# A change to a kernel

A Trainium2 kernel in raw Bass. Each change is traced through the code before it is run; then its result is given, and at the end why.

## The inputs

The reference program's inputs, by name, type and shape:

~~~text
x: float32 [3125, 32]
src: int32 [100000]
dst: int32 [100000]
edge_attr_4: float32 [100000, 4]
edge_weight: float32 [100000]
L2_gnn_conv_w: float32 [3, 8, 32, 32]
L2_gnn_conv_b: float32 [3, 8, 32]
L2_gnn_wc: float32 [3, 3, 32]
L2_gnn_bg: float32 [3, 4, 32]
L3_gnn_W1: float32 [64, 64]
L3_gnn_b1: float32 [64]
L3_gnn_W2: float32 [64, 128]
L3_gnn_b2: float32 [128]
L3_gnn_W3: float32 [128, 64]
L3_gnn_b3: float32 [64]
L3_gnn_W4: float32 [64, 32]
L3_gnn_b4: float32 [32]
~~~

## The kernel

This version passes the check below. Parts that the changes do not touch are left out, as marked.

~~~python
from contextlib import ExitStack, contextmanager
import concourse.bass as bass
from concourse import mybir
F32, I32, U32, BF16 = mybir.dt.float32, mybir.dt.int32, mybir.dt.uint32, mybir.dt.bfloat16
I16, U8 = mybir.dt.int16, mybir.dt.uint8
ALU, ACT, AX = mybir.AluOpType, mybir.ActivationFunctionType, mybir.AxisListType
N, E, D = 3125, 100000, 32
P = 128
HI = -(-N // P)
NPAD = HI * P
RUN = -(-(N + E) // P)
DMA_TILES, HOT_TILES = 21, 16
CT = DMA_TILES + HOT_TILES
SETS = (DMA_TILES, DMA_TILES, DMA_TILES - HOT_TILES)
CHUNKS = -(-(RUN + 1) // CT)
COLS = CHUNKS * CT
HOT = HOT_TILES * P
BANK = 512
# ... lines 19 to 22 left out
SPLIT = 3 * D
# ... lines 24 to 33 left out
DST_BLOCKS = 5
DST_GROUPS = HI // DST_BLOCKS
DST_NODES = DST_BLOCKS * P
BUCKETS = DST_GROUPS * HI
FILLS = BUCKETS + 3 * DST_GROUPS
TILE, QUADS, STEPS1 = BANK, 4, 58
SUBS = TILE // P
TILES = QUADS * STEPS1
SLOTS = TILES * TILE
PER = SLOTS // P
CHUNK = QUADS * TILE
FILLER = BUCKETS * P + KEY_BIAS
TABLE_BLOCKS = HI
BLOCK_BITS, BLOCK_BYTES = 5, 4 * D * 2
GROUP_BIT = SUBS * BLOCK_BITS
assert HI % DST_BLOCKS == 0 and E + BUCKETS * (P - 1) + DST_GROUPS * (TILE - P) <= SLOTS
assert EF + FILLS <= SORT and FILLER < 16256
def expected_step(i):
    first, last = (b * (E // BUCKETS + P // 2) // TILE for b in (i, i + 1))
# ... lines 53 to 59 left out
ONE_SHARE, TWO_SHARES, MLP_SHARE = (SETS[1], CT), (SETS[2], CT), (SETS[1], SETS[1] + BANK // P)
def dma_columns(k, share):
    first, end = share
    if k < CHUNKS - 1:
        return [t for t in range(CT) if not first <= t < end]
    return [t for t in range(LAST_TILES) if not first <= t < min(end, LAST_HOT_END)]
def program(nc, x, src, dst, edge_weight, conv_w, conv_b, wc, bg, W1, b1, W2, b2, W3, b3, W4, b4, out):
    ctx = ExitStack()
    keys_dram = nc.dram_tensor("keys_dram", [2, P, SORT], I32, kind="Internal").ap()
    sorted_dram = nc.dram_tensor("sorted_dram", [2, P * SORT], I32, kind="Internal").ap()
# ... lines 70 to 75 stand in the diff
    step_dst_dram = nc.dram_tensor("step_dst_dram", [STEPS1, QUADS, TILE], I16, kind="Internal").ap()
    step_src_dram = nc.dram_tensor("step_src_dram", [STEPS1, QUADS, TILE], I16, kind="Internal").ap()
    def by_step(rows):
        return rows.rearrange("(q k s) -> k q s", q=QUADS, k=STEPS1)
    def step_row(rows, k):
# ... lines 81 to 83 left out
    edges_dram = [nc.dram_tensor(f"edges_dram{o}", [E + 1, 2], I32, kind="Internal").ap() for o in range(2)]
    table_dram = nc.dram_tensor("table_dram", [NPAD, D], F32, kind="Internal").ap()
    scan_dram = nc.dram_tensor("scan_dram", [P * COLS, D], F32, kind="Internal").ap()
    scan_rows = scan_dram.rearrange("(p t) c -> p t c", p=P)
    hot_index_dram = nc.dram_tensor("hot_index_dram", [len(SETS), CHUNKS * HOT_TILES, P], I16, kind="Internal").ap()
    table_nodes = table_dram.rearrange("(h p) c -> p h c", p=P)
    @contextmanager
    def phase(*names):
        with ExitStack() as own:
# ... lines 93 to 96 left out
            first = nums[0]
            for num, after in zip(nums, nums[1:] + [None]):
                if after != num + 1:
                    nc.gpsimd.dma_reset(range(first, num + 1))
                    nc.all_engine_barrier(sems_to_clear=range(first, num + 1))
                    first = after
    def chain(engine, sem):
        count = [0]
        def link(instruction):
            count[0] += 1
            instruction.then_inc(sem, 1)
            engine.wait_ge(sem, count[0])
        return link
    with ctx:
        def sb(name, shape, dt=F32, stack=ctx):
            return stack.enter_context(nc.sbuf_tensor(name, shape, dt))
# ... lines 113 to 121 left out
        tile_info = sb("tile_info", [1, TILES], I32)
        group_base = sb("group_base", [P, PER])
        crossing = sb("crossing", [P, QUADS - 1, HI])
        weight = sb("weight", [P, COLS])
        real = sb("real", [P, COLS])
        degree = sb("degree", [P, HI])
        inv_root = sb("inv_root", [P, HI])
        state = sb("state", [P, HI, D])
        rows = sb("rows", [P, HI, D])
        ends = sb("ends", [P, HI, D])
        spare = sb("spare", [P, HI, D])
        parts = sb("parts", [P, TABLE_BLOCKS, 4, D], BF16)
# ... lines 134 to 136 left out
        identity = sb("identity", [P, P])
        sum_parts = sb("sum_parts", [SPLIT, D], BF16)
        minus_parts = sb("minus_parts", [SPLIT, D], BF16)
        def split_rows(link, of, cols=slice(0, HI)):
# ... lines 141 to 257 left out
            turned = own.enter_context(nc.psum_tensor("turned", [P, SORT], F32))
            with phase("iota_done", "vec") as (block, iota_done, vec):
                @block.gpsimd
                def _(pool):
                    pool.iota(bit[:, :], [[0, LOG_N - LOG_F]], base=0, channel_multiplier=1).then_inc(iota_done, 1)
# ... lines 263 to 335 left out
                def _(sp):
                    sort_sync(sp, 1, sort_in, turn_ready, keys_out)
                @block.tensor
                def _(pe):
                    sort_tensor(pe, turn_ready, turned_done, copied)
                @block.scalar
                def _(act):
                    sort_scalar(act, turned_done, copied)
                @block.vector
                def _(dve):
                    sort_vector(dve, chain(dve, vec), sort_in, turn_ready, copied)
# ... lines 347 to 360 left out
            base = sb("base", [P, BUCKETS + 1], F32, own)
# ... lines 362 to 378 left out
            tmp = sb("tmp", [P, COLS], F32, own)
# ... lines 380 to 405 left out
            first = sb("first", [P, 1], F32, own)
# ... lines 407 to 409 left out
            sums = own.enter_context(nc.psum_tensor("sums", [P, BANK], F32))
# ... lines 411 to 498 left out
                def _(act):
                    sort_scalar(act, turned_done, copied)
                    act.wait_ge(root_ready, 1)
                    act.activation(stat[:, 2, :], stat[:, 1, :], ACT.Sqrt).then_inc(root_done, 1)
# ... lines 503 to 719 left out
        index_rows = hot_space = hot = act_hot = far = moved = None
# ... lines 721 to 732 left out
        BY_SRC, BY_DST = 0, 1
# ... lines 734 to 751 left out
        def root(act, norm_ready, norm_root, count):
            act.wait_ge(norm_ready, count)
            act.activation(stat[:, 2, :], stat[:, 1, :], ACT.Sqrt).then_inc(norm_root, 1)
# ... lines 755 to 763 left out
        def gather_chunks(pool, o, chunk_in, used, share):
            for k in range(CHUNKS):
                gather_chunk(pool, o, k, chunk_in, used, share)
            for i in range(2):
                pool.wait_ge(chunk_in[i], dmas_until(CHUNKS - 2 + i, share))
# ... lines 769 to 799 left out
        def hot_index_of(s, c):
            return hot_index_dram[s, c * HOT_TILES:(c + 1) * HOT_TILES, :].rearrange("i p -> (i p)").partition_broadcast(P)
# ... lines 802 to 808 left out
        def load_first_index(sp, s, index_rows, hot_index_in, hot_ready, act_hot_ready):
            sp.wait_ge(hot_ready, CHUNKS * len(DVE_BLOCKS))
            sp.wait_ge(act_hot_ready, CHUNKS * len(ACT_BLOCKS))
            sp.dma_start(index_rows[0][:, :], hot_index_of(s, 0)).then_inc(hot_index_in[0], 16)
# ... lines 813 to 886 left out
        def store_chunk(sp, k, staged_ready, stored):
            sp.wait_ge(staged_ready, k + 1)
            sp.dma_start(scan_rows[:, k * CT:(k + 1) * CT, :], staged[k % 2][:, :, :]).then_inc(stored[k % 2], 16)
        def turn_last(pe, turned, last_ready, last_turned, joined_ready):
            pe.wait_ge(last_ready, 1)
            nc.tensor.transpose(turned[0:D, 0:P], last_row[:, :], identity[:, :]).then_inc(last_turned, 1)
            pe.wait_ge(joined_ready, 1)
            nc.tensor.transpose(turned[:, P:P + D], last_t[:, 0:P], identity[0:D, 0:D]).then_inc(last_turned, 1)
        def join_runs(dve, link, o, op, turned, last_turned, joined_ready):
            V = nc.vector
            link(V.memset(last_t[:, 0:1], 0.0))
            dve.wait_ge(last_turned, 1)
            link(V.tensor_tensor_scan(last_t[:, 1:P + 1], whole[o][:, :], turned[0:D, 0:P], 0.0, ALU.mult, op))
            V.drain().then_inc(joined_ready, 1)
        def fix_ends(dve, link, op, turned, last_turned, fix_in, fix_ready):
            dve.wait_ge(last_turned, 2)
            dve.wait_ge(fix_in, 16)
            link(nc.vector.tensor_tensor(fix[:, :], fix[:, :], turned[:, P:P + D], op))
            nc.vector.drain().then_inc(fix_ready, 1)
# ... lines 906 to 934 left out
        def scan_value(dve, link, k, o, op, staged_ready, result_ready):
            carry(link, k, value, result[(k - 1) % 2])
            if k >= 2:
                dve.wait_ge(staged_ready, k - 1)
            link(nc.vector.tensor_tensor_scan(flat(result[k % 2]), inside_of(o, k), flat(value), 0.0, ALU.mult, op))
            nc.vector.drain().then_inc(result_ready, 1)
        def keep_last(link, last_ready):
            link(nc.vector.tensor_copy(last_row[:, :], result[(CHUNKS - 1) % 2][:, :, 1 + LAST]))
            nc.vector.drain().then_inc(last_ready, 1)
        def wait_rows(dve, k, chunk_in, share, row_ready, shares=1):
            dve.wait_ge(chunk_in[k % 2], dmas_until(k, share))
            dve.wait_ge(row_ready, (k + 1) * shares)
        COMMON = ("chunk_in0", "chunk_in1", "used", "vec", "result_ready", "staged_ready", "stored0", "stored1",
                  "last_ready", "last_turned", "joined_ready", "fix_in", "fix_ready", "ends_in",
                  "rows_ready", "table_in", "norm_ready", "norm_root")
        HOTS_ = ("hot_index_in0", "hot_index_in1", "hot_ready", "hot_used", "far_ready", "act_hot_ready", "act_hot_used",
                 "acc_done", "acc_moved", "sum_done", "row_ready")
        FIRST_PART, SECOND_PART = range(0, 16), range(16, len(DVE_BLOCKS))
        def sum_chunk(dve, link, k, factor, chunk_in, row_ready, used, share=ONE_SHARE, shares=1):
# ... lines 954 to 991 left out
                    def _(pe):
                        multiply_hot(pe, SHARES, hot, act_hot, acc, moved, summed, hot_ready, hot_used, act_hot_ready, act_hot_used, acc_done, acc_moved, sum_done, row_ready)
                        turn_last(pe, acc[0], last_ready, last_turned, joined_ready)
                    @block.scalar
                    def _(act):
                        scalar_chunks(act, SHARES, index_rows, far, act_hot, hot_index_in, far_ready, act_hot_ready, act_hot_used, acc, moved, summed,
                                      acc_done, acc_moved, sum_done, used, row_ready, result_ready, stored, staged_ready)
                        root(act, norm_ready, norm_root, 1)
# ... lines 1000 to 1021 left out
        with ExitStack() as own:
# ... lines 1023 to 1034 left out
            acc = [own.enter_context(nc.psum_tensor(f"acc1_{i}", [P, 2 * TILE], F32)) for i in range(3)]
            rise = [own.enter_context(nc.psum_tensor(f"rise{i}", [P, TILE], F32)) for i in range(2)]
            with ExitStack() as early:
                slot_dst = sb("slot_dst", [P, PER], I16, early)
                slot_weight = sb("slot_weight", [P, PER], F32, early)
                tmp = sb("tmp1", [P, PER], F32, early)
                with phase("vec", "root_ready", "root_done", "slots_ready", "slots_out", "src_in0", "src_in1", "made", "made_out0", "made_out1", "made_out2") as (
# ... lines 1042 to 1044 left out
                    def _(pool):
                        pool.iota(pick[:, 0, :], [[0, P]], base=0, channel_multiplier=1,
                                  allow_small_or_imprecise_dtypes=True).then_inc(root_ready, 1)
                    @block.sync
                    def _(sp):
                        for k in range(STEPS1 + 2):
                            if k < STEPS1:
                                if k >= 2:
                                    sp.wait_ge(made, k - 1)
                                sp.dma_start(index_rows[k % 2][:, :], step_row(step_src_dram, k)).then_inc(src_in[k % 2], 16)
                            if k >= 2:
                                c = k - 2
                                sp.wait_ge(made, c + 1)
                                sp.dma_start(source_dram[c], source[c % 3][:, :]).then_inc(made_out[c % 3], 16)
                        sp.wait_ge(slots_ready, 2)
                        sp.dma_start(slot_dst_dram.rearrange("(p t) -> p t", p=P), slot_dst[:, :]).then_inc(slots_out, 16)
# ... lines 1061 to 1067 stand in the diff
                    def _(act):
                        act.wait_ge(root_ready, 2)
                        act.activation(slot_weight[:, :], slot_weight[:, :], ACT.Sqrt).then_inc(root_done, 1)
                    @block.vector
                    def _(dve):
# ... lines 1073 to 1075 left out
                        link(V.tensor_tensor(slot_dst[:, :], tmp[:, :], group_base[:, :], ALU.subtract))
                        V.drain().then_inc(slots_ready, 1)
                        w_got = got_src[:, :, 1].bitcast(F32)
                        link(V.tensor_scalar(tmp[:, :], w_got, 0.0, None, ALU.is_gt))
                        link(V.tensor_scalar(slot_weight[:, :], w_got, 1e-30, None, ALU.max))
# ... lines 1081 to 1086 stand in the diff
                                at = float(q * D + D - 1)
                                link(V.tensor_scalar(pick[:, q, :], pick[:, 0, :], at, None, ALU.is_equal))
                        for k in range(STEPS1):
                            dve.wait_ge(src_in[k % 2], 16 * (k // 2 + 1))
                            if k >= 3:
                                dve.wait_ge(made_out[k % 3], 16 * (k // 3))
                            V.tensor_scalar(source[k % 3][:, :], index_rows[k % 2][:, :], node_f[:, 0:1],
                                            None, ALU.is_equal).then_inc(made, 1)
            GROUPS = 5
            GROUP = HI // GROUPS
            AHEAD = 2
            def load_index(sp, k, index_in):
                sp.dma_start(index_rows[k % 3][:, :], step_row(step_dst_dram, k % STEPS1)).then_inc(index_in[k % 3], 16)
            def index_loads(k):
                return len([j for j in range(AHEAD, k + 1) if j % 3 == k % 3])
            def load_source(sp, k, source_in):
                sp.dma_start(source[k % 3][:, :], source_dram[k]).then_inc(source_in[k % 3], 16)
# ... lines 1104 to 1110 left out
            with phase("index_in0", "index_in1", "index_in2", "source_in0", "source_in1", "factor_in0", "factor_in1", "hot_ready") as (
                    block, index_in0, index_in1, index_in2, source_in0, source_in1, factor_in0, factor_in1, hot_ready):
                index_in = (index_in0, index_in1, index_in2)
# ... lines 1114 to 1123 left out
                def _(dve):
                    for k in range(STEPS1, STEPS1 + AHEAD):
                        dve.wait_ge(index_in[k % 3], 16)
                        for b in range(DST_BLOCKS):
                            make_hot(k, b, hot_ready)
            with nc.Fori(0, 10):
                with phase("vec", "index_in0", "index_in1", "index_in2", "source_in0", "source_in1", "source_in2", "factor_in0", "factor_in1", "factor_in2",
                           "hot_ready", "tile_done", "tile_moved", "sum_done", "risen_ready", "best_ready", "turned_ready",
# ... lines 1132 to 1262 left out
                    def _(dve):
# ... lines 1264 to 1303 left out
                        for q in range(QUADS - 1):
                            to = spare if q else cross_best
# ... lines 1306 to 1309 left out
                        for k in range(STEPS1, STEPS1 + AHEAD):
                            for b in range(DST_BLOCKS):
                                hot_block(k, b)
                        dve.wait_ge(ends_in, 16 * BUCKETS)
                        for g in range(DST_GROUPS):
# ... lines 1315 to 1477 stand in the diff
                root(act, norm_ready, norm_root, 1)
            @block.sync
            def _(sp):
                sp.wait_ge(rows_ready, 1)
                sp.dma_start(table_nodes, state[:, :, :]).then_inc(table_in, 16)
                sp.wait_ge(table_in, 16)
            @block.vector
            def _(dve):
# ... lines 1486 to 1488 left out
                nc.vector.drain().then_inc(rows_ready, 1)
                split_rows(link, state)
        PAIRS = -(-CT // 2)
        STEP = BANK // P
        STEPS = [(i, min(STEP, PAIRS - i)) for i in range(0, PAIRS, STEP)]
        NS = len(STEPS)
        with ExitStack() as own:
# ... lines 1496 to 1503 left out
            message = [sb(f"message{i}", [P, 2 * PAIRS, 2 * D], F32, own) for i in range(2)]
# ... lines 1505 to 1560 left out
                def _(pool):
                    gather_chunks(pool, BY_DST, chunk_in, used, MLP_SHARE)
                    gather_ends(pool, BY_DST, scan_dram, stored, 16 * CHUNKS // 2, fix_in, fix_ready, (ends_in_,))
# ... lines 1564 to 1763 left out
~~~

## The check

Each version is built for the chip and then run in the instruction-level simulator with its race detector on. The run must end, and the outputs must be finite and agree with the reference within bounds. A version can fail by a data race, a semaphore race, a deadlock, NaN or inf, wrong values, a read of memory that it has not written, or a refusal by the build. The simulator fills memory that was never written with NaN and refuses most reads of bytes that still belong to an earlier tile.

## Change 1, to the kernel above

~~~diff
--- before.py
+++ after.py
@@ -70,6 +70,8 @@
     slot_dst_dram = nc.dram_tensor("slot_dst_dram", [SLOTS], I16, kind="Internal").ap()
     slot_src_dram = nc.dram_tensor("slot_src_dram", [SLOTS], I16, kind="Internal").ap()
     slot_weight_dram = nc.dram_tensor("slot_weight_dram", [SLOTS], F32, kind="Internal").ap()
+    slot_raw_dram = nc.dram_tensor("slot_raw_dram", [SLOTS], F32, kind="Internal").ap()
+    root_dram = nc.dram_tensor("root_dram", [NPAD], F32, kind="Internal").ap()
     slot_inside_dram = nc.dram_tensor("slot_inside_dram", [SLOTS], U8, kind="Internal").ap()
     source_dram = nc.dram_tensor("source_dram", [STEPS1, P, CHUNK], BF16, kind="Internal").ap()
     best_dram = nc.dram_tensor("best_dram", [SLOTS + 1, D], F32, kind="Internal").ap()
@@ -1061,7 +1063,9 @@
                         sp.dma_start(slot_weight_dram.rearrange("(p t) -> p t", p=P), slot_weight[:, :]).then_inc(slots_out, 16)
                         sp.wait_ge(slots_out, 32)
                         sp.dma_start(step_dst_dram, by_step(slot_dst_dram)).then_inc(slots_out, 16)
-                        sp.wait_ge(slots_out, 48)
+                        sp.wait_ge(slots_ready, 3)
+                        sp.dma_start(slot_raw_dram.rearrange("(p t) -> p t", p=P), tmp[:, :]).then_inc(slots_out, 16)
+                        sp.wait_ge(slots_out, 64)
                         for i in range(3):
                             sp.wait_ge(made_out[i], 16 * len(range(i, STEPS1, 3)))
                     @block.scalar
@@ -1081,6 +1085,8 @@
                         V.drain().then_inc(root_ready, 1)
                         dve.wait_ge(root_done, 1)
                         link(V.tensor_tensor(slot_weight[:, :], slot_weight[:, :], tmp[:, :], ALU.mult))
+                        V.drain().then_inc(slots_ready, 1)
+                        link(V.tensor_copy(tmp[:, :], w_got))
                         V.drain().then_inc(slots_ready, 1)
                         for q in range(QUADS - 1, -1, -1):
                             if q < QUADS - 1:
@@ -1315,163 +1321,257 @@
                             link(V.tensor_tensor(cross_best[:, :, :], cross_best[:, :, :], group_best[:, g, :, :], ALU.max))
                         link(V.tensor_tensor(rows[:, :, :], rows[:, :, :], cross_best[:, :, :], ALU.add))
                         split_rows(link, rows)
-        with ExitStack() as hots:
-            chunk_buffers(hots, 2)
-            hot_buffers(hots, 2)
-            with phase("vec", "norm_ready", "norm_root", "rows_ready", "table_in", "index_in") as (
-                    block, vec, norm_ready, norm_root, rows_ready, table_in, index_in):
-                @block.scalar
-                def _(act):
-                    root(act, norm_ready, norm_root, 1)
-                @block.sync
-                def _(sp):
-                    sp.dma_start(index_rows[0][:, :], hot_index_of(1, 0)).then_inc(index_in, 16)
-                    sp.wait_ge(index_in, 16)
-                    sp.wait_ge(rows_ready, 1)
-                    sp.dma_start(table_nodes, rows[:, :, :]).then_inc(table_in, 16)
-                    sp.wait_ge(table_in, 16)
-                @block.vector
-                def _(dve):
-                    link = chain(dve, vec)
-                    V = nc.vector
-                    link(V.tensor_tensor(ends[:, :, :], state[:, :, :], rows[:, :, :], ALU.add))
-                    layer_norm(dve, link, norm_ready, norm_root, 1, state[:, :, :], ends[:, :, :])
-                    link(V.tensor_tensor(rows[:, :, :], state[:, :, :], inv_root[:, :].unsqueeze(2).broadcast_to([P, HI, D]), ALU.mult))
-                    V.drain().then_inc(rows_ready, 1)
-                    split_rows(link, rows[:, :, :])
-            GATES = (0, 4, 6)
-            GW = len(GATES) * D
-            with ExitStack() as own:
-                gate_w = sb("gate_w", [D + 1, 3, D], F32, own)
-                bias_in = sb("bias_in", [D + 1, 3, GW], F32, own)
-                peep = sb("peep", [P, D], F32, own)
-                flat_t = hot_space[0:D + 1, 0:2 * NPAD].bitcast(F32)
-                cell = spare
-                gate = hot_space[:, 2 * NPAD:2 * (NPAD + HI * D)].bitcast(F32).rearrange("p (h c) -> p h c", c=D)
-                psum = [own.enter_context(nc.psum_tensor(f"bank{i}", [P, BANK], F32)) for i in range(8)]
-                acc, summed = psum[0:7], psum[7]
-                with nc.Fori(0, 3) as layer:
-                    with phase(*COMMON, *HOTS_, "weights_in", "bias_ready", "agg_ready", "agg_turned", "flat_ready", "gates_done", "act_done",
-                               "out_ready", "out_done", "ends_in1", "ends_in2", "ends_in3", "ends_in4") as (
-                            block, chunk_in0, chunk_in1, used, vec, result_ready, staged_ready, stored0, stored1,
-                            last_ready, last_turned, joined_ready, fix_in, fix_ready, ends_in_, rows_ready, table_in, norm_ready, norm_root,
-                            hot_index_in0, hot_index_in1, hot_ready, hot_used, far_ready, act_hot_ready, act_hot_used, acc_done, acc_moved, sum_done, row_ready,
-                            weights_in, bias_ready, agg_ready, agg_turned, flat_ready, gates_done, act_done,
-                            out_ready, out_done, ends_in1, ends_in2, ends_in3, ends_in4):
-                        ends_in_ = (ends_in_, ends_in1, ends_in2, ends_in3, ends_in4)
-                        chunk_in, stored, hot_index_in = (chunk_in0, chunk_in1), (stored0, stored1), (hot_index_in0, hot_index_in1)
-                        turned_banks = ((psum[GROUPS], 0, BANK // P), (psum[GROUPS + 1], BANK // P, GROUP))
-                        def columns(g):
-                            return slice(g * GROUP, (g + 1) * GROUP)
-                        def of_gate(i, g):
-                            return psum[g][:, 0:GROUP * GW].rearrange("p (h n) -> p h n", n=GW)[:, :, i * D:(i + 1) * D]
-                        @block.sync
-                        def _(sp):
-                            for i, g in enumerate(GATES):
-                                sp.dma_start(gate_w[0:D, i, :], conv_w[bass.ds(layer, 1), g, :, :].rearrange("l k n -> (l k) n")).then_inc(weights_in, 16)
-                                for r, gg in enumerate((g, g + 1)):
-                                    sp.dma_start(bias_in[D:D + 1, r, i * D:(i + 1) * D], conv_b[bass.ds(layer, 1), gg, :]).then_inc(weights_in, 16)
-                                sp.dma_start(bias_in[D:D + 1, 2, i * D:(i + 1) * D], bg[bass.ds(layer, 1), (0, 2, 3)[i], :]).then_inc(weights_in, 16)
-                            sp.dma_start(peep[:, :], wc[bass.ds(layer, 1), 2, :].broadcast_to([P, D])).then_inc(weights_in, 16)
-                            for k in range(CHUNKS + 2):
-                                if k < CHUNKS:
-                                    load_hot_index(sp, (1,), k, index_rows, hot_index_in, hot_ready, act_hot_ready)
+        SUBTILES = TILES * SUBS
+        STEP_SUBS = QUADS * SUBS
+        TURN = SUBTILES // 8
+        GATES = (0, 4, 6)
+        GW = len(GATES) * D
+        assert TURN <= P and 4 * TURN <= BANK
+        with ExitStack() as own:
+            dst_col = sb("dst_col", [P, SUBTILES], F32, own)
+            w_col = sb("w_col", [P, SUBTILES], F32, own)
+            node_row = sb("node_row", [P, DST_NODES], I16, own)
+            BEFORE = BANK - P
+            identity16 = sb("identity16", [P, 2 * BANK], BF16, own)
+            root_row = sb("root_row", [SPLIT, NPAD], F32, own)
+            flat_t = sb("flat_t", [SPLIT + 1, NPAD], F32, own)
+            source = [sb(f"sources{i}", [P, CHUNK], BF16, own) for i in range(3)]
+            HOTS2 = 8
+            dst_hot = [sb(f"dst_hots{i}", [P, DST_NODES], BF16, own) for i in range(HOTS2)]
+            found = [sb(f"found{i}", [P, STEP_SUBS, SPLIT], BF16, own) for i in range(2)]
+            weighed = [sb(f"weighed{i}", [P, STEP_SUBS, D], F32, own) for i in range(2)]
+            message = [sb(f"edge_message{i}", [P, STEP_SUBS, SPLIT], BF16, own) for i in range(2)]
+            gate_w = sb("gate_w", [SPLIT + 1, 3, D], F32, own)
+            bias_in = sb("bias_in", [SPLIT + 1, 3, GW], F32, own)
+            peep = sb("peep", [P, D], F32, own)
+            gate = sb("gate", [P, HI, D], F32, own)
+            cell = spare
+            with ExitStack() as early:
+                dst_rows = sb("dst_by_subtile", [TURN, 8, P], I16, early)
+                dst_f = sb("dst_f", [TURN, 8, P], F32, early)
+                w_rows = sb("w_by_subtile", [TURN, 8, P], F32, early)
+                turned = [early.enter_context(nc.psum_tensor(f"turned_cols{i}", [P, 2, BANK], F32)) for i in range(2)]
+                with phase("vec", "norm_ready", "norm_root", "rows_in", "root_out", "root_in", "iota_done", "dst_ready", "cols_turned", "rooted") as (
+                        block, vec, norm_ready, norm_root, rows_in, root_out, root_in, iota_done, dst_ready, cols_turned, rooted):
+                    def by_subtile(of):
+                        return of.rearrange("(a s p) -> s a p", a=8, p=P)
+                    @block.gpsimd
+                    def _(pool):
+                        pool.iota(node_row[:, :], [[1, DST_NODES]], base=0, channel_multiplier=0).then_inc(iota_done, 1)
+                        pool.wait_ge(iota_done, 1)
+                    @block.scalar
+                    def _(act):
+                        root(act, norm_ready, norm_root, 1)
+                        act.wait_ge(cols_turned, 1)
+                        act.activation(dst_col[:, :].rearrange("p (b f) -> p b f", b=2), turned[0][:, :, 0:4 * TURN], ACT.Copy).then_inc(rooted, 1)
+                        act.wait_ge(cols_turned, 2)
+                        act.activation(w_col[:, :].rearrange("p (b f) -> p b f", b=2), turned[1][:, :, 0:4 * TURN], ACT.Copy).then_inc(rooted, 1)
+                        act.wait_ge(rooted, 2)
+                    @block.sync
+                    def _(sp):
+                        sp.dma_start(dst_rows[:, :, :], by_subtile(slot_dst_dram)).then_inc(rows_in, 16)
+                        sp.dma_start(w_rows[:, :, :], by_subtile(slot_raw_dram)).then_inc(rows_in, 16)
+                        sp.dma_start(root_dram.rearrange("(h p) -> p h", p=P), inv_root[:, :], allow_slow_non_contiguous=True).then_inc(root_out, 16)
+                        sp.wait_ge(root_out, 16)
+                        sp.dma_start(root_row[:, :], root_dram.partition_broadcast(SPLIT)).then_inc(root_in, 16)
+                        sp.wait_ge(root_in, 16)
+                    @block.tensor
+                    def _(pe):
+                        for i, (of, ready) in enumerate(((dst_f, dst_ready), (w_rows, rows_in))):
+                            pe.wait_ge(ready, 32 if i else 1)
+                            for c in range(8):
+                                last = nc.tensor.transpose(turned[i][:, c // 4, c % 4 * TURN:(c % 4 + 1) * TURN], of[:, c, :], identity[0:TURN, 0:TURN])
+                            last.then_inc(cols_turned, 1)
+                    @block.vector
+                    def _(dve):
+                        link = chain(dve, vec)
+                        V = nc.vector
+                        link(V.memset(identity16[:, :], 0.0))
+                        link(V.tensor_copy(identity16[:, BEFORE:BANK], identity[:, :]))
+                        dve.wait_ge(rows_in, 32)
+                        V.tensor_copy(dst_f[:, :, :], dst_rows[:, :, :]).then_inc(dst_ready, 1)
+                        link(V.memset(flat_t[SPLIT:SPLIT + 1, :], 1.0))
+                        link(V.tensor_tensor(ends[:, :, :], state[:, :, :], rows[:, :, :], ALU.add))
+                        layer_norm(dve, link, norm_ready, norm_root, 1, state[:, :, :], ends[:, :, :])
+                        link(V.tensor_tensor(rows[:, :, :], state[:, :, :], inv_root[:, :].unsqueeze(2).broadcast_to([P, HI, D]), ALU.mult))
+                        split_rows(link, rows[:, :, :])
+            sums = own.enter_context(nc.psum_tensor("sums_by_dst", [P, 7 * BANK], F32))
+            rows_found = own.enter_context(nc.psum_tensor("rows_found", [P, BANK], F32))
+            REST = DST_GROUPS * BANK
+            with nc.Fori(0, 3) as layer:
+                with phase("vec", "weights_in", "bias_ready", "source_in0", "source_in1", "source_in2", "tile_found", "tile_moved", "found_used",
+                           "message_ready", "hot_ready", "added", "closed", "flat_ready", "gates_done", "act_done", "out_ready", "out_done") as (
+                        block, vec, weights_in, bias_ready, source_in0, source_in1, source_in2, tile_found, tile_moved, found_used,
+                        message_ready, hot_ready, added, closed, flat_ready, gates_done, act_done, out_ready, out_done):
+                    source_in = (source_in0, source_in1, source_in2)
+                    WEIGHTS_IN = 16 * (len(GATES) * 6 + 1)
+                    def columns(g):
+                        return slice(g * GROUP, (g + 1) * GROUP)
+                    def of_gate(i, g):
+                        return sums[:, g * BANK:g * BANK + GROUP * GW].rearrange("p (h n) -> p h n", n=GW)[:, :, i * D:(i + 1) * D]
+                    def subtile_of(k, i):
+                        q, j = divmod(i, SUBS)
+                        return (q * STEPS1 + k) * SUBS + j
+                    @block.sync
+                    def _(sp):
+                        for i, g in enumerate(GATES):
+                            for part in range(3):
+                                sp.dma_start(gate_w[part * D:(part + 1) * D, i, :], conv_w[bass.ds(layer, 1), g, :, :].rearrange("l k n -> (l k) n")).then_inc(weights_in, 16)
+                            for r, gg in enumerate((g, g + 1)):
+                                sp.dma_start(bias_in[SPLIT:SPLIT + 1, r, i * D:(i + 1) * D], conv_b[bass.ds(layer, 1), gg, :]).then_inc(weights_in, 16)
+                            sp.dma_start(bias_in[SPLIT:SPLIT + 1, 2, i * D:(i + 1) * D], bg[bass.ds(layer, 1), (0, 2, 3)[i], :]).then_inc(weights_in, 16)
+                        sp.dma_start(peep[:, :], wc[bass.ds(layer, 1), 2, :].broadcast_to([P, D])).then_inc(weights_in, 16)
+                        for k in range(STEPS1):
+                            if k >= 3:
+                                sp.wait_ge(tile_found, (k - 2) * QUADS)
+                            sp.dma_start(source[k % 3][:, :], source_dram[k]).then_inc(source_in[k % 3], 16)
+                        sp.wait_ge(weights_in, WEIGHTS_IN)
+                    @block.tensor
+                    def _(pe):
+                        table = parts[:, :, :, :].rearrange("p b s c -> p (b s c)").bitcast(U8)
+                        def number_of(k, q, use):
+                            tile = q * STEPS1 + k
+                            number = pe.alloc_register(f"{use}{tile}")
+                            pe.load([number], tile_info[0:1, tile:tile + 1])
+                            return pe.snap(number, donate=True, min_val=0, max_val=DST_GROUPS << GROUP_BIT)
+                        def sources_of(k, q):
+                            number = number_of(k, q, "from")
+                            return [table[:, bass.ds(((number // (1 << (j * BLOCK_BITS))) % (1 << BLOCK_BITS) * BLOCK_BYTES).with_bounds(
+                                min_val=0, max_val=(HI - 1) * BLOCK_BYTES, guaranteed_mod_val=0, out_of_modulus=BLOCK_BYTES), SPLIT * 2)].bitcast(BF16)
+                                for j in range(SUBS)]
+                        def sums_of(k, q):
+                            group = (number_of(k, q, "to") // (1 << GROUP_BIT)).with_bounds(min_val=0, max_val=DST_GROUPS - 1)
+                            return (sums[0:SPLIT, bass.ds(group * BANK, BANK)], sums[0:SPLIT, REST:REST + DST_GROUPS * P][:, bass.ds(group * P, P)])
+                        def own_rows(h):
+                            return parts[:, h, 0:3, :].rearrange("p s c -> p (s c)")
+                        def bank(i):
+                            return sums[0:SPLIT, i * BANK:(i + 1) * BANK]
+                        for i in range(DST_GROUPS + 1):
+                            for r in range(BANK // P):
+                                h = i * DST_BLOCKS + r if i < DST_GROUPS else (r + 1) * DST_BLOCKS - 1
+                                at = BEFORE - r * P
+                                nc.tensor.matmul(bank(i), own_rows(h), identity16[:, at:at + BANK], start=(r == 0), stop=False)
+                        nc.tensor.matmul(bank(DST_GROUPS + 1), own_rows(HI - 1), identity16[:, BEFORE:BEFORE + BANK], start=True, stop=False)
+                        for k in range(STEPS1 + 2):
+                            c = k - 2
+                            for q in range(QUADS):
+                                sources = sources_of(k, q) if k < STEPS1 else None
+                                to = sums_of(c, q) if c >= 0 else None
+                                if sources:
+                                    m = k * QUADS + q
+                                    if not q:
+                                        pe.wait_ge(source_in[k % 3], 16 * (k // 3 + 1))
+                                    if m:
+                                        pe.wait_ge(tile_moved, m)
+                                    for j in range(SUBS):
+                                        i = q * SUBS + j
+                                        last = nc.tensor.matmul(rows_found[:, j * SPLIT:(j + 1) * SPLIT], source[k % 3][:, i * P:(i + 1) * P], sources[j],
+                                                                start=True, stop=True)
+                                    last.then_inc(tile_found, 1)
+                                if to:
+                                    if not q:
+                                        pe.wait_ge(message_ready, c + 1)
+                                    for i in range(q * SUBS, (q + 1) * SUBS):
+                                        n = c * STEP_SUBS + i
+                                        pe.wait_ge(hot_ready, n + 1)
+                                        nc.tensor.matmul(to[0], message[c % 2][:, i, :], dst_hot[n % HOTS2][:, 0:BANK], start=False, stop=False)
+                                        nc.tensor.matmul(to[1], message[c % 2][:, i, :], dst_hot[n % HOTS2][:, BANK:DST_NODES], start=False, stop=False).then_inc(added, 1)
+                        for i in range(DST_GROUPS + 2):
+                            nc.tensor.matmul(bank(i), own_rows(0), identity16[:, BANK:2 * BANK], start=False, stop=True).then_inc(closed, 1)
+                        pe.wait_ge(bias_ready, 1)
+                        for g in range(GROUPS):
+                            pe.wait_ge(flat_ready, g + 1)
+                            for h in range(GROUP):
+                                at = (g * GROUP + h) * P
+                                last = nc.tensor.matmul(sums[:, g * BANK + h * GW:g * BANK + (h + 1) * GW], flat_t[:, at:at + P],
+                                                        gate_w[:, :, :].rearrange("k g n -> k (g n)"), start=True, stop=True)
+                            last.then_inc(gates_done, 1)
+                    @block.scalar
+                    def _(act):
+                        for m in range(TILES):
+                            k, q = divmod(m, QUADS)
+                            if not q and k >= 2:
+                                act.wait_ge(found_used, k - 1)
+                            act.wait_ge(tile_found, m + 1)
+                            act.activation(found[k % 2][:, q * SUBS:(q + 1) * SUBS, :], rows_found[:, 0:SUBS * SPLIT].rearrange("p (i c) -> p i c", c=SPLIT),
+                                           ACT.Copy).then_inc(tile_moved, 1)
+                        for g in range(GROUPS + 1):
+                            if g < GROUPS:
+                                act.wait_ge(gates_done, g + 1)
+                                act.activation(ends[:, columns(g), :], of_gate(0, g), ACT.Sigmoid).then_inc(act_done, 1)
+                                act.activation(gate[:, columns(g), :], of_gate(1, g), ACT.Tanh).then_inc(act_done, 1)
+                            if g:
+                                act.wait_ge(out_ready, g)
+                                was = columns(g - 1)
+                                act.activation(gate[:, was, :], gate[:, was, :], ACT.Sigmoid).then_inc(out_done, 1)
+                                act.activation(cell[:, was, :], cell[:, was, :], ACT.Tanh).then_inc(out_done, 1)
+                    @block.vector
+                    def _(dve):
+                        link = chain(dve, vec)
+                        V = nc.vector
+                        dve.wait_ge(weights_in, WEIGHTS_IN)
+                        bias = gate_w[SPLIT:SPLIT + 1, :, :].rearrange("k g n -> k (g n)")
+                        link(V.tensor_tensor(bias, bias_in[SPLIT:SPLIT + 1, 0, :], bias_in[SPLIT:SPLIT + 1, 1, :], ALU.add))
+                        link(V.tensor_tensor(bias, bias, bias_in[SPLIT:SPLIT + 1, 2, :], ALU.add))
+                        V.drain().then_inc(bias_ready, 1)
+                        def hot_subtile(c, i):
+                            if c < 0:
+                                return
+                            n, s = c * STEP_SUBS + i, subtile_of(c, i)
+                            if n >= HOTS2:
+                                dve.wait_ge(added, n - HOTS2 + 1)
+                            V.tensor_scalar(dst_hot[n % HOTS2][:, :], node_row[:, :], dst_col[:, s:s + 1], None, ALU.is_equal).then_inc(hot_ready, 1)
+                        def make_messages(k, stage):
+                            if not 0 <= k < STEPS1:
+                                return
+                            of, t, to = found[k % 2], weighed[k % 2][:, :, :], message[k % 2]
+                            if stage == 0:
+                                dve.wait_ge(tile_moved, (k + 1) * QUADS)
+                                link(V.tensor_tensor(t, of[:, :, 0:D], of[:, :, D:2 * D], ALU.add))
+                            elif stage == 1:
+                                link(V.tensor_tensor(t, t, of[:, :, 2 * D:SPLIT], ALU.add))
+                                V.drain().then_inc(found_used, 1)
+                            elif stage == 2:
+                                of_step = w_col[:, :].rearrange("p (q k j) -> p k q j", q=QUADS, j=SUBS)[:, k, :, :]
+                                link(V.tensor_tensor(t.rearrange("p (q j) c -> p q j c", q=QUADS), t.rearrange("p (q j) c -> p q j c", q=QUADS),
+                                                     of_step.unsqueeze(3).broadcast_to([P, QUADS, SUBS, D]), ALU.mult))
+                            elif stage == 3:
                                 if k >= 2:
-                                    store_chunk(sp, k - 2, staged_ready, stored)
-                            load_first_index(sp, 1, index_rows, hot_index_in, hot_ready, act_hot_ready)
-                            sp.wait_ge(hot_index_in[0], 16 * (CHUNKS // 2))
-                            for g in range(GROUPS):
-                                sp.wait_ge(rows_ready, g + 1)
-                                sp.dma_start(table_nodes[:, columns(g), :], gate[:, columns(g), :]).then_inc(table_in, 16)
-                            sp.wait_ge(table_in, 16 * GROUPS)
-                            sp.wait_ge(weights_in, 16 * 13)
-                        @block.gpsimd
-                        def _(pool):
-                            gather_chunks(pool, BY_DST, chunk_in, used, ONE_SHARE)
-                            gather_ends(pool, BY_DST, scan_dram, stored, 16 * CHUNKS // 2, fix_in, fix_ready, ends_in_)
-                        @block.tensor
-                        def _(pe):
-                            multiply_hot(pe, (1,), hot, act_hot, acc, moved, summed, hot_ready, hot_used, act_hot_ready, act_hot_used, acc_done, acc_moved, sum_done, row_ready)
-                            turn_last(pe, acc[0], last_ready, last_turned, joined_ready)
-                            for g in range(GROUPS):
-                                pe.wait_ge(agg_ready, g + 1)
-                                if g:
-                                    pe.wait_ge(flat_ready, 2 * g)
-                                for bank, first, end in turned_banks:
-                                    for h in range(first, end):
-                                        last = nc.tensor.transpose(bank[0:D, (h - first) * P:(h - first + 1) * P], ends[:, g * GROUP + h, :], identity[:, :])
-                                last.then_inc(agg_turned, 1)
-                                if not g:
-                                    pe.wait_ge(bias_ready, 1)
-                                pe.wait_ge(flat_ready, 2 * (g + 1))
-                                for h in range(GROUP):
-                                    at = (g * GROUP + h) * P
-                                    last = nc.tensor.matmul(psum[g][:, h * GW:(h + 1) * GW], flat_t[:, at:at + P],
-                                                            gate_w[:, :, :].rearrange("k g n -> k (g n)"), start=True, stop=True)
-                                last.then_inc(gates_done, 1)
-                        @block.scalar
-                        def _(act):
-                            scalar_chunks(act, (1,), index_rows, far, act_hot, hot_index_in, far_ready, act_hot_ready, act_hot_used, acc, moved, summed,
-                                          acc_done, acc_moved, sum_done, used, row_ready, result_ready, stored, staged_ready)
-                            for g in range(GROUPS + 1):
-                                if g < GROUPS:
-                                    act.wait_ge(agg_turned, g + 1)
-                                    for bank, first, end in turned_banks:
-                                        at = (g * GROUP + first) * P
-                                        n = (end - first) * P
-                                        act.activation(flat_t[0:D, at:at + n], bank[0:D, 0:n], ACT.Copy).then_inc(flat_ready, 1)
-                                    act.wait_ge(gates_done, g + 1)
-                                    act.activation(ends[:, columns(g), :], of_gate(0, g), ACT.Sigmoid).then_inc(act_done, 1)
-                                    act.activation(gate[:, columns(g), :], of_gate(1, g), ACT.Tanh).then_inc(act_done, 1)
-                                if g:
-                                    act.wait_ge(out_ready, g)
-                                    was = columns(g - 1)
-                                    act.activation(gate[:, was, :], gate[:, was, :], ACT.Sigmoid).then_inc(out_done, 1)
-                                    act.activation(cell[:, was, :], cell[:, was, :], ACT.Tanh).then_inc(out_done, 1)
-                        @block.vector
-                        def _(dve):
-                            link = chain(dve, vec)
-                            V = nc.vector
-                            dve.wait_ge(weights_in, 16 * 13)
-                            bias = gate_w[D:D + 1, :, :].rearrange("k g n -> k (g n)")
-                            link(V.tensor_tensor(bias, bias_in[D:D + 1, 0, :], bias_in[D:D + 1, 1, :], ALU.add))
-                            link(V.tensor_tensor(bias, bias, bias_in[D:D + 1, 2, :], ALU.add))
-                            V.drain().then_inc(bias_ready, 1)
-                            for k in range(CHUNKS + 1):
-                                if k < CHUNKS:
-                                    hot_blocks(dve, (1,), k, FIRST_PART, index_rows, hot, hot_index_in, hot_ready, hot_used)
-                                if k:
-                                    sum_chunk(dve, link, k - 1, weight, chunk_in, row_ready, used)
-                                if k < CHUNKS:
-                                    hot_blocks(dve, (1,), k, SECOND_PART, index_rows, hot, hot_index_in, hot_ready, hot_used)
-                                if k:
-                                    scan_value(dve, link, k - 1, BY_DST, ALU.add, staged_ready, result_ready)
-                            keep_last(link, last_ready)
-                            join_runs(dve, link, BY_DST, ALU.add, acc[0], last_turned, joined_ready)
-                            fix_ends(dve, link, ALU.add, acc[0], last_turned, fix_in, fix_ready)
-                            link(V.memset(flat_t[D:D + 1, :], 1.0))
-                            def by_root(to, of, g):
-                                link(V.tensor_tensor(to[:, columns(g), :], of[:, columns(g), :],
-                                                     inv_root[:, columns(g)].unsqueeze(2).broadcast_to([P, GROUP, D]), ALU.mult))
-                            for g in range(GROUPS + 2):
-                                if g < GROUPS:
-                                    dve.wait_ge(ends_in_[g], 16 * GROUP)
-                                    by_root(ends, ends, g)
-                                    V.drain().then_inc(agg_ready, 1)
-                                if 1 <= g <= GROUPS:
-                                    was = columns(g - 1)
-                                    dve.wait_ge(act_done, 2 * g)
-                                    link(V.tensor_tensor(cell[:, was, :], ends[:, was, :], gate[:, was, :], ALU.mult))
-                                    link(V.tensor_tensor(gate[:, was, :], cell[:, was, :], peep[:, :].unsqueeze(1).broadcast_to([P, GROUP, D]), ALU.mult))
-                                    link(V.tensor_tensor(gate[:, was, :], gate[:, was, :], of_gate(2, g - 1), ALU.add))
-                                    V.drain().then_inc(out_ready, 1)
-                                if g >= 2:
-                                    was = columns(g - 2)
-                                    dve.wait_ge(out_done, 2 * (g - 1))
-                                    link(V.tensor_tensor(rows[:, was, :], gate[:, was, :], cell[:, was, :], ALU.mult))
-                                    by_root(gate, rows, g - 2)
-                                    V.drain().then_inc(rows_ready, 1)
-                                    split_rows(link, gate, was)
+                                    dve.wait_ge(added, (k - 1) * STEP_SUBS)
+                                link(V.tensor_copy(to[:, :, 0:D], t))
+                            elif stage == 4:
+                                link(V.tensor_tensor(t, t, to[:, :, 0:D], ALU.subtract))
+                            elif stage == 5:
+                                link(V.tensor_copy(to[:, :, D:2 * D], t))
+                            elif stage == 6:
+                                V.tensor_tensor(to[:, :, 2 * D:SPLIT], t, to[:, :, D:2 * D], ALU.subtract).then_inc(message_ready, 1)
+                        for k in range(1, STEPS1 + 2):
+                            for i in range(STEP_SUBS):
+                                hot_subtile(k - 2, i)
+                                if i % 2:
+                                    make_messages(k - 1, i // 2)
+                        dve.wait_ge(closed, DST_GROUPS + 2)
+                        def by_root(to, of, g):
+                            link(V.tensor_tensor(to[:, columns(g), :], of[:, columns(g), :],
+                                                 inv_root[:, columns(g)].unsqueeze(2).broadcast_to([P, GROUP, D]), ALU.mult))
+                        for g in range(GROUPS + 2):
+                            if g < GROUPS:
+                                for at, of, n in ((g * DST_NODES, g * BANK, BANK), (g * DST_NODES + BANK, REST + g * P, P)):
+                                    V.tensor_tensor(flat_t[0:SPLIT, at:at + n], sums[0:SPLIT, of:of + n], root_row[:, at:at + n], ALU.mult)
+                                V.drain().then_inc(flat_ready, 1)
+                            if 1 <= g <= GROUPS:
+                                was = columns(g - 1)
+                                dve.wait_ge(act_done, 2 * g)
+                                link(V.tensor_tensor(cell[:, was, :], ends[:, was, :], gate[:, was, :], ALU.mult))
+                                link(V.tensor_tensor(gate[:, was, :], cell[:, was, :], peep[:, :].unsqueeze(1).broadcast_to([P, GROUP, D]), ALU.mult))
+                                link(V.tensor_tensor(gate[:, was, :], gate[:, was, :], of_gate(2, g - 1), ALU.add))
+                                V.drain().then_inc(out_ready, 1)
+                            if g >= 2:
+                                was = columns(g - 2)
+                                dve.wait_ge(out_done, 2 * (g - 1))
+                                link(V.tensor_tensor(rows[:, was, :], gate[:, was, :], cell[:, was, :], ALU.mult))
+                                by_root(gate, rows, g - 2)
+                                split_rows(link, gate, was)
         with phase("vec", "norm_ready", "norm_root", "rows_ready", "table_in") as (block, vec, norm_ready, norm_root, rows_ready, table_in):
             @block.scalar
             def _(act):
~~~

### Trace

1. The hunks, in order.
- Hunk 1 adds the DRAM tensors `slot_raw_dram` [SLOTS] and `root_dram` [NPAD].
- Hunk 2 adds an SP wait `slots_ready` 3 and a store of `tmp` to `slot_raw_dram`. The last `slots_out` wait goes from 48 to 64.
- Hunk 3 adds a DVE drain on `slots_ready` and a copy of `w_got` into `tmp`.
- Hunk 4 replaces the gather/scan layers with a set-up phase (`turned`, `dst_col`, `w_col`, `root_row`, `identity16`) and a loop on PSUM `sums` (7 banks) and `rows_found` (1 bank), with new semaphores.

2. Constants: HI=25, NPAD=3200, SUBS=4, TILES=232, SLOTS=118784, SUBTILES=928, TURN=116, STEP_SUBS=16, DST_NODES=640, REST=2560, GROUP=5, GW=96, SPLIT=96, BEFORE=384.

3. Hunks 2 and 3. `slots_ready` reaches 1 after `slot_dst`, 2 after the weight product, and 3 after the linked copy into `tmp`. Does the copy overwrite `tmp` under the product's read? The product is linked and a drain follows, so it does not. SP prints `wait_ge(slots_ready, 2)` before both slot stores and waits 3 before the raw store. `slots_out` gets four DMAs, 64 in all, and the wait at 32 comes before the third is issued. The third DMA stays in flight beside the fourth, but only the full 64 is waited for. The DVE does not wait on `slots_out`, so the late third increment closes no cycle.

4. Set-up phase, loads. `by_subtile` gives 8·116·128 = 118784 elements. `rows_in` carries two DMAs, and both the DVE and the PE wait for 32. `root_dram` is written, `root_out` 16 is waited for, and only then is it broadcast into `root_row`. The transposes write `turned[i][:, c//4, (c%4)·116 : +116]`, at most column 464 of 512, inside one bank. ACT copies after `cols_turned` 1 and 2. While ACT reads `turned[0]`, the PE writes `turned[1]`, two other banks. Column c·116+s of `dst_col` is subtile a·116+s, so the index equals `subtile_of`. `identity16` is memset over all 1024 columns before its copy. `dst_f` is released by `dst_ready` on the copy itself. The bodies of `layer_norm` and `split_rows` are left out.

5. SBUF space: `flat_t` and `root_row` take 12800 B each, `source` 12288, `dst_hot` 10240, `found` and `message` 6144 each, `weighed` 4096, `dst_col` and `w_col` 7424, the early tensors 10240. That is under 100 KiB, and the chunk and hot buffers are gone. The lasting total cannot be formed. PSUM holds 4 banks early and 7+1 after `early` closes.

6. Seeding of `sums`. For i<5 bank i gets h=5i+r at columns r·128, with `start` on r=0 covering all 512 columns. Bank 5 gets h=4, 9, 14, 19 and bank 6 gets h=24 at its first 128 columns. `to[1]` is column 2560+128·group: groups 0 to 3 in bank 5, group 4 at 3072 in bank 6. Every later matmul without `start` lands on partitions 0 to 95 with bits set, so it adds. The closing matmuls use `identity16[:, 512:1024]`, which is zero.

7. `rows_found` handshake. The PE waits `tile_moved` m before tile m; ACT waits `tile_found` m+1 before reading. For m=0 no wait is needed, since the previous trip ended at the phase barrier. Four `start=True` matmuls share the bank at columns 0, 96, 192, 288, and none accumulates. `found[k%2]` is rewritten after `found_used` k-1, raised after stage 1 of step k-2. SP reloads `source[k%3]` after `tile_found` (k-2)·4: for k=3 that is 4, all tiles of step 0. The PE wait for k=57 is 16·20, and slot 0 receives loads 0, 3, …, 57, which are 20.

8. Messages and hot tiles. Is there a cycle? DVE trip k=1 makes only messages of step 0, needing `tile_moved` 4, which the PE's k=0 supplies. In trip 2, `hot_subtile(0, 8)` waits `added` 1. The PE at k=2, q=0 first waits `tile_moved` 8 and issues tile 8 (its copy, not its issue, needs `found_used` 1, already raised in trip 1), then waits `message_ready` 1 and `hot_ready` 1, both available. Stage 0 of step 1 at i=1 waits `tile_moved` 8, from PE k=1. At k=2, q=1 the PE waits `tile_moved` 9, which needs `found_used` 1 only. At k=3, q=1 it needs `found_used` 2, raised at i=3 of trip 2. Stage 3 of step 2 in trip 3, i=7, waits `added` 16, done in PE k=2. The last trip, k=59, makes hot tiles for c=57, total 928. No cycle appears.

9. Same-engine neighbours. Stage 6 is unlinked and reads `weighed[k%2]`, which stage 0 of step k+2 rewrites. Linked stages of step k+1 stand between, though they wait on `vec`, not on `message_ready`; they complete later in the FIFO queue. This is a possible detector complaint, not a shown one.

10. Gate stage. The DVE at g reads `sums[0:96, g·512:+512]` and then `sums[0:96, 2560+128g:+128]`, after `closed` 7, and drains into `flat_ready`. The PE writes bank g after `flat_ready` g+1, so its overwrite follows the read of bank g. ACT reads bank g after `gates_done` g+1, twice, with `act_done` counting 2g+2. Can the DVE be in bank g then? Its read `of_gate(2, g)` comes in trip g+1 after `act_done` 2(g+1), so ACT has finished. Its first reads in trip g+1 are banks g+1 and 5 or 6, which ACT and the gate matmuls never touch. The PE writes bank g+1 only after `flat_ready` g+2, while the DVE then reads bank g. The banks stay apart. The two unlinked `flat_t` writes have disjoint columns.

11. `gate[was]` is rewritten by ACT after `out_ready` g and read after `out_done` 2(g-1). `ends` columns are written by ACT before the DVE's `act_done` wait. `parts` is rewritten after `closed`, when all PE reads of it are complete. `bias_in` row 96 is filled in 3×3 pieces, and `weights_in` totals 3·6+1 = 19 DMAs, matching `WEIGHTS_IN`. Partition 96 is a quadrant start and both inputs share it.

12. Build risks. Each PE trip allocates registers through `number_of`, a few live at once with `donate=True`. The output at a register-held PSUM offset is fp32. The Trainium skill does not say whether the builder accepts it, or how the detector bounds it. The encoding of `tile_info` is left out; a group value of 5 is allowed by `max_val` but bounded to 4 in `sums_of`, and whether padding tiles carry 5 is not printed. That filler slots hold weight zero in `w_got` is likewise not printed; the older path masked only values not above zero.

13. No printed line gives a certain fault. The riskiest new access is the dynamic accumulation `matmul(to[0], …)` into `sums` beside later DVE reads, closed by `dve.wait_ge(closed, DST_GROUPS + 2)`, as matmuls complete in program order. Remaining doubt lies in the group bound and the builder. The forecast is a pass.

Verdict before the run: it passes the check (chance of passing: 57 in 100).

### Result

The version passed the check. It also gave the right result on a Trainium2 chip.

## Why change 1 passed

A near version failed with a data race:

~~~text
PsumBankConflict: PSUM bank conflict (core 0): Activation READ(rows_found) and the earlier PE WRITE(rows_found) both use PSUM bank 7, partitions 0-31, and nothing orders them: the earlier instruction is PE instruction #32477 and engine Activation is only synchronized with PE instructions through #32476.
Prior Instruction I-39720 :  PE Matmult out=[dt.float32@rows_found_set+192:[[512, 128], [1, 96]]] in=[dt.bfloat16@parts_set:R[PE_tmp_39718][[3200, 128], [1, 96]], dt.bfloat16@sources0_set+256:[[2048, 128], [1, 128]]] start_tensor_calc=True stop_tensor_calc=True tile_size=(128, 128) tile_position=(0, 0) 
[cut]
~~~

From that version to this one (the hunks that bear on the fault; 7 others are left out):

~~~diff
--- before.py
+++ after.py
@@ -1451,23 +1458,25 @@
                                 sources = sources_of(k, q) if k < STEPS1 else None
                                 to = sums_of(c, q) if c >= 0 else None
-                                for j in range(SUBS):
-                                    i = q * SUBS + j
-                                    if sources:
-                                        m = k * PAIRS2 + i // 2
-                                        if not i:
-                                            pe.wait_ge(source_in[k % 3], 16 * (k // 3 + 1))
-                                        if m >= 2 and not i % 2:
-                                            pe.wait_ge(pair_moved, m - 1)
-                                        at = (m % 2 * 2 + i % 2) * SPLIT
-                                        last = nc.tensor.matmul(rows_found[:, at:at + SPLIT], source[k % 3][:, i * P:(i + 1) * P], sources[j], start=True, stop=True)
-                                        if i % 2:
-                                            last.then_inc(pair_done, 1)
-                                    if to:
+                                if sources:
+                                    m = k * QUADS + q
+                                    if not q:
+                                        pe.wait_ge(source_in[k % 3], 16 * (k // 3 + 1))
+                                    if m:
+                                        pe.wait_ge(tile_moved, m)
+                                    for j in range(SUBS):
+                                        i = q * SUBS + j
+                                        last = nc.tensor.matmul(rows_found[:, j * SPLIT:(j + 1) * SPLIT], source[k % 3][:, i * P:(i + 1) * P], sources[j],
+                                                                start=True, stop=True)
+                                    last.then_inc(tile_found, 1)
+                                if to:
+                                    if not q:
+                                        pe.wait_ge(message_ready, c + 1)
+                                    for i in range(q * SUBS, (q + 1) * SUBS):
                                         n = c * STEP_SUBS + i
-                                        if not i:
-                                            pe.wait_ge(message_ready, c + 1)
                                         pe.wait_ge(hot_ready, n + 1)
-                                        nc.tensor.matmul(to[0], message[c % 2][:, i, :], dst_hot[n % HOTS2][:, 0:BANK], start=False, stop=True)
-                                        nc.tensor.matmul(to[1], message[c % 2][:, i, :], dst_hot[n % HOTS2][:, BANK:DST_NODES], start=False, stop=True).then_inc(added, 1)
+                                        nc.tensor.matmul(to[0], message[c % 2][:, i, :], dst_hot[n % HOTS2][:, 0:BANK], start=False, stop=False)
+                                        nc.tensor.matmul(to[1], message[c % 2][:, i, :], dst_hot[n % HOTS2][:, BANK:DST_NODES], start=False, stop=False).then_inc(added, 1)
+                        for i in range(DST_GROUPS + 2):
+                            nc.tensor.matmul(bank(i), own_rows(0), identity16[:, BANK:2 * BANK], start=False, stop=True).then_inc(closed, 1)
                         pe.wait_ge(bias_ready, 1)
                         for g in range(GROUPS):
@@ -1480,12 +1489,11 @@
                     @block.scalar
                     def _(act):
-                        for m in range(STEPS1 * PAIRS2):
-                            k, i = divmod(m, PAIRS2)
-                            if not i and k >= 2:
+                        for m in range(TILES):
+                            k, q = divmod(m, QUADS)
+                            if not q and k >= 2:
                                 act.wait_ge(found_used, k - 1)
-                            act.wait_ge(pair_done, m + 1)
-                            at = m % 2 * 2 * SPLIT
-                            act.activation(found[k % 2][:, 2 * i:2 * i + 2, :], rows_found[:, at:at + 2 * SPLIT].rearrange("p (i c) -> p i c", c=SPLIT),
-                                           ACT.Copy).then_inc(pair_moved, 1)
+                            act.wait_ge(tile_found, m + 1)
+                            act.activation(found[k % 2][:, q * SUBS:(q + 1) * SUBS, :], rows_found[:, 0:SUBS * SPLIT].rearrange("p (i c) -> p i c", c=SPLIT),
+                                           ACT.Copy).then_inc(tile_moved, 1)
                         for g in range(GROUPS + 1):
                             if g < GROUPS:
~~~

The weakest place is `rows_found`, a [P, BANK] fp32 tensor that is one PSUM bank, written by the PE and read by ACT. The Trainium skill's page "PSUM — Partial Sum Buffer" states the deciding rule: two engines in one bank and quadrant collide even on disjoint columns. The message applies the same rule.

This version hands the whole bank back and forth. `pe.wait_ge(tile_moved, m)` holds tile m's four matmuls until ACT has copied tile m-1. `act.wait_ge(tile_found, m + 1)` holds the copy until the last matmul, which carries the increment, completes.

The near version double-buffered by columns inside that bank: pairs alternated between columns 0 and 192, and the PE waited only `pair_moved, m - 1`, and only for `m >= 2`. That frees the columns of pair m-2 but leaves the copy of pair m-1 unordered. I-39720 writes `rows_found_set+192` from `sources0_set+256`, so i=2; this is likely pair 1 of step 0, which has no wait. ACT's read of columns 0 to 191 follows `pair_done` only, through #32476, while #32477 writes bank 7. No chip run of the near version is shown. This version also gave the right result on a chip.

The trace in hindsight. Step 7 decided it: it paired `tile_moved` m with `tile_found` m+1, though without stating the bank rule, and step 13 ranked `sums` riskier than `rows_found`. Step 10 is false in "banks g+1 and 5 or 6, which ACT and the gate matmuls never touch": that holds for banks 5 and 6 only; bank g+1 is written after `flat_ready` g+2 and read by ACT after `gates_done` g+2. Steps 4 and 12 rested on left-out lines (`layer_norm`, `split_rows`, `tile_info`, filler weights). The pass settles the build of the register-held PSUM offset and step 9's possible complaint; the group bound and filler weights are settled for the tested inputs.

To carry over. When a change has the PE write and another engine read one PSUM tensor in turns, check that the PE's wait covers the most recent read of that bank, not just the last read of the same columns. Column halves of one bank do not double-buffer.
